# A change to a kernel

A Trainium2 kernel in raw Bass. Each change is traced through the code before it is run; then its result is given, and at the end why.

## The inputs

From the reference program:

~~~python
kernel_name = 'mk_gps_d1_gnn_r8_0f00c7'
~~~

The reference program's inputs, by name, type and shape:

~~~text
x: float32 [1250, 512]
src: int32 [20000]
dst: int32 [20000]
L0_gnn_W: float32 [512, 512]
L0_gnn_b: float32 [512]
L0_mix_Wq: float32 [512, 512]
L0_mix_bq: float32 [512]
L0_mix_Wk: float32 [512, 512]
L0_mix_bk: float32 [512]
L0_mix_Wv: float32 [512, 512]
L0_mix_bv: float32 [512]
L0_mix_Wo: float32 [512, 512]
L0_mix_bo: float32 [512]
L0_ffn_Wq: float32 [512, 512]
L0_ffn_Wgate: float32 [512, 4]
L0_ffn_Wk: float32 [512, 512]
L0_ffn_Wv: float32 [512, 512]
L0_ffn_Wb: float32 [512, 8]
L0_ffn_Wa: float32 [512, 8]
L0_ffn_A_log: float32 [8]
L0_ffn_dt_bias: float32 [8]
L0_ffn_Wg: float32 [512, 512]
L0_ffn_o_norm_weight: float32 [64]
L0_ffn_Wo: float32 [512, 512]
~~~

## The kernel

This version passes the check below. Parts that the changes do not touch are left out, as marked.

~~~python
import concourse.bass as bass
from concourse import mybir
from contextlib import ExitStack
import numpy as np
N, D, H, DH = 1250, 512, 8, 64
P = 125
NT = N // P
KC = D // 128
NE = 20000
EPP = NE // P
E = 4
SLOTS = 2 * N
CL = 64
SCH = 2 * CL
NSC = -(-SLOTS // SCH)
PSLOTS = NSC * SCH
NCK = 2 * NSC
HB = H // 2
HW2 = HB * DH
# ... lines 20 to 70 left out
    same = a[:, None] // CL == a[None, :] // CL
# ... lines 72 to 79 left out
def gps_layer(nc, d, out):
# ... lines 81 to 85 left out
    with ctx:
# ... lines 87 to 93 left out
        o_slots = nc.dram_tensor("o_slots", [PSLOTS + DUMP, D], f32, kind="Internal").ap()
# ... lines 95 to 122 left out
        onorm = sb("onorm", [P, DH])
# ... lines 124 to 152 left out
        seen = big[0:P, NB * EPP:2 * NB * EPP].rearrange("p (b j) -> p b j", b=NB)
# ... lines 154 to 184 left out
        alike = masks[:, (3 + LEVELS) * CL + 128:(3 + LEVELS) * CL + 256]
        lg = sb("lg", [P, NT, E + 2 * H])
        rt = tA[0:P, :, :].rearrange("p a n -> p (a n)")[:, 0:10 * NT * H].rearrange("p (a t h) -> p a t h", a=10, t=NT)
        sc = sb("sc", [P, E, NT])
        rk = sb("rk", [P, E, NT])
        sel = sb("sel", [P, E, NT])
        pos = sb("pos", [P, E, NT])
        tots = sb("tots", [P, E * NT])
        offs = sb("offs", [P, E * NT])
        one40 = sb("one40", [P, E * NT])
        fst = sb("fst", [P, E, NT])
        c_pos = sb("c_pos", [P, 2, NT])
        c_w = sb("c_w", [P, 2, NT])
        c_m = sb("c_m", [P, 2, NT])
        c_f = sb("c_f", [P, 2, NT])
        c_t = sb("c_t", [P, 2, NT])
        sp_t = sb("sp_t", [P, 4, NT])
        posi = sb("posi", [128, 2, NT], i32)
        gb = sb("gb", [128, NT, 2, 2 * H])
        nrm = sb("nrm", [128, 4, 2 * H])
        bet = sb("bet", [128, NCK, HB])
        bdec = sb("bdec", [128, NCK, HB])
        gtot = sb("gtot", [128, NCK, HB])
        stepT = sb("stepT", [128, 3, CL])
        headT = sb("headT", [128, 3, CL])
        gamT = sb("gamT", [128, 3, CL])
        pairs16 = sb("pairs16", [128, CL], f16)
        zpad = zeros16[0:PSLOTS - SLOTS, :].bitcast(f32)
        state = sb("state", [128, 2, HB, DH])
        sdec = big[:, 18 * D:18 * D + HW2].rearrange("p (j e) -> p j e", e=DH)
        xTu = xT[:, :, :].rearrange("p k n -> p (k n)")
        Wu = W[:, 0:4, :, :].rearrange("p w k n -> p (w k n)")
        def unit(buf, n):
            return buf[:, n * D:(n + 1) * D].rearrange("p (a n) -> p a n", n=CL)
        def half_unit(buf, n):
            return buf[:, n * D // 2:(n + 1) * D // 2].bitcast(f16).rearrange("p (a n) -> p a n", n=CL)
        tAu, tBu, tCu = (t[:, :, :].rearrange("p a n -> p (a n)") for t in (tA, tB, tC))
        ot = [big[:, s * D:(s + 1) * D].rearrange("p (c n) -> p c n", c=2) for s in range(2)]
        xnu = xn[:, :, :].rearrange("p a n -> p (a n)")
        arow = [unit(rows_all, s) for s in range(2)]
        grow = [unit(rows_all, 2 + s) for s in range(2)]
        EBS = [unit(rows_all, 4 + s) for s in range(2)]
        EB = [unit(xnu, s) for s in range(2)]
        qkn = [big[:, (10 + 2 * s) * D:(12 + 2 * s) * D] for s in range(2)]
        kp = [unit(big, 14 + s) for s in range(2)]
        vp = [unit(big, 16 + s) for s in range(2)]
        kqF = [buf[:, n * D:(n + 2) * D].rearrange("p (a w n) -> p a w n", w=2, n=CL) for buf, n in ((big, 22), (xTu, 0))]
        kF, qF = ([f[:, :, w, :] for f in kqF] for w in range(2))
        kG = [[unit(xTu, 2 + 2 * p + s) for s in range(2)] for p in range(2)]
        AT = [unit(big, 21), xTu[:, 3 * (N + 3) + 1:3 * (N + 3) + 1 + D].rearrange("p (a n) -> p a n", n=CL)]
        kD = [[unit(Wu, 2 * p + s) for s in range(2)] for p in range(2)]
        qG = [[unit(Wu, 4 + 2 * p + s) for s in range(2)] for p in range(2)]
        PT = [[unit(Wu, 8 + 2 * p + s) for s in range(2)] for p in range(2)]
        TF = [[unit(big, 8 + 11 * p + s) for s in range(2)] for p in range(2)]
        lateT = [gbp[:, :, :].rearrange("p c n -> p (c n)"), iota[:, :].bitcast(f32)] + [xT[:, k, LATE * P:N] for k in (2, 3)]
        T0, TT, RES = (unit(big, 2 + n) for n in range(3))
        RES16, FIX16 = (half_unit(big, 4 + n) for n in range(2))
        AT16 = [half_unit(tAu, s) for s in range(2)]
        B16 = [[half_unit(tAu, 2 + s) for s in range(2)], [half_unit(big, 14 + s) for s in range(2)]]
        TM = [tBu[:, s * D:(s + 1) * D].bitcast(f16).rearrange("p (a w n) -> p a w n", w=2, n=CL) for s in range(2)]
        TT16, MT16 = ([m[:, :, w, :] for m in TM] for w in range(2))
        yv = [tCu[:, c * HW2:(c + 1) * HW2].rearrange("p (j e) -> p j e", e=DH) for c in range(2)]
        zt = [tCu[:, D + c * HW2:D + (c + 1) * HW2].rearrange("p (j e) -> p j e", e=DH) for c in range(2)]
        MB, TB, TTB, DA, DB = (0, 1), (2, 4), (3, 5), 6, 7
        bank = ctx.enter_context(nc.psum_tensor("bank", [128, 8, 512], f32))
        S = {n: sem(n) for n in (
            "consts_loaded", "ident_loaded", "edges_loaded", "bias_loaded", "small_loaded",
            "eps_added", "rstd_done", "xn_done", "xT_psum", "xT_done", "iota_loaded",
            "k_psum", "relu_step", "k_exp", "k_done", "v_psum", "v_done", "kv_psum", "kv_done", "bq_ready",
            "q_psum", "q_exp", "q_done", "den_psum", "den_done", "den_stored", "share_loaded", "q_scaled", "ks_ready", "fold_psum", "fold_done",
            "h_psum", "h_done", "mix_psum", "mix_done", "filled", "onehots_done", "cells_done", "sort_oh", "sort_used", "sorted", "rounds_done", "off_psum", "round_step", "scalars", "onehots_used", "count_done", "counted", "loops_added", "deg_psum", "deg_rows_loaded", "pool_added", "deg_final", "dinv_done", "hs_done", "agg_psum", "agg_sum", "agg_done",
            "logit_psum", "gate_step", "gate_exp", "pos_psum", "pos_ready",
            "f_psum", "f_act", "ss_done", "rn_done", "rows_done",
            "gb_loaded", "gb_ready", "step_exp", "rows_made", "decay_psum", "decay_exp", "scal_done",
            "slot_rows_written",
# ... lines 260 to 266 stand in the diff
        W_loaded = [sem(f"W{i}_loaded") for i in range(5)]
        gathered = [sem(f"gathered{b}") for b in range(4)]
        out_stored = [sem(f"out_stored{b}") for b in range(2)]
        arow_loaded, grow_loaded, qk_loaded, kp_loaded, vp_loaded, o_stored = (
            [sem(f"{n}{s}") for s in range(2)] for n in ("arow_loaded", "grow_loaded", "qk_loaded", "kp_loaded", "vp_loaded", "o_stored"))
        x_loaded = [sem(f"x_loaded{g}") for g in range(2)]
        block = ctx.enter_context(nc.Block())
        class Step:
            def __init__(self, eng, s, base=0):
                self.eng, self.s, self.n, self.base = eng, s, 0, base
            def __call__(self, ins):
                self.n += 1
                ins.then_inc(self.s, 1)
                self.eng.wait_ge(self.s, self.base + self.n)
        def tt3(ap):
            return ap.rearrange("p (h e) -> p h e", e=DH)
        def bc(ap, n):
            return ap.unsqueeze(2).broadcast_to([ap.shape[0], ap.shape[1], n])
        def bm(ap, n):
            return ap.unsqueeze(1).broadcast_to([ap.shape[0], n, ap.shape[1]])
        def level_count(u, lv):
            return (LEVELS - 1) * u + lv
        def m_count(u, lv):
            return (FLIP - 1) * u + lv
        def b_count(u, lv):
            return (2 * LEVELS - FLIP - 1) * u + lv + max(lv - FLIP + 1, 0)
        def feature_count(t, w):
            if w == 3:
                return 3 * NT + t + 1 if t else 7
            return 3 * (NT - 2) + 2 + LAST_ROWS.index((t, w)) if t >= NT - 2 else 3 * t + w + (1 if t < 2 else 2)
        def feature_bank(t, w):
            return (5, 2, 3, 4)[t % 4] if w == 3 else 2 + w
        def head_bank(t):
            return (DA, DB)[t - EARLY]
        def settled(eng):
            eng.wait_ge(S["filled"], FILLS)
        def got(t, c):
            return big[:, (2 + 2 * t + c) * D:(3 + 2 * t + c) * D]
        def row_tile(t):
            return big[:, t % 8 * 3 * D:(t % 8 + 1) * 3 * D]
        def sort_after_q(u):
            return SORT_KV * (NT - SORT_FROM) + SB * min(2 * u, 8 + u)
        def aggregated(t):
            return rows_all[0:P, (t - 4) * D:(t - 3) * D] if t >= 4 else (tB, tC)[t // 2][0:P, t % 2, :]
        def last_sum(dve, V, t):
            dve.wait_ge(S["y_psum"], t + 1)
            if t >= 2:
                dve.wait_ge(out_stored[t % 2], 32 * (t // 2))
            V.tensor_tensor(tC[0:P, t % 2, :], bank[0:P, 6 + t % 2, :], x_all[:, t, :], ALU.add).then_inc(S["y_done"], 1)
        @block.sync
        def _(sp):
            for n, name in enumerate(("src", "dst")):
                sp.dma_start(ei[:, n, :], d[name].rearrange("(p j) -> p j", p=P)).then_inc(S["edges_loaded"], 16)
            def load_x(t):
                for p0, p1 in ((0, XR), (XR, P)):
                    sp.dma_start(x_all[p0:p1, t, :], d["x"][t * P + p0:t * P + p1, :]).then_inc(x_loaded[t // LB], 16)
            for t in range(LB):
                load_x(t)
            sp.dma_start(ident[:, :], d["ident"]).then_inc(S["ident_loaded"], 16)
            sp.dma_start(LT[:, :], d["tri"]).then_inc(S["ident_loaded"], 16)
            sp.dma_start(b_k, d["L0_mix_bk"].partition_broadcast(96)).then_inc(S["ident_loaded"], 16)
            sp.dma_start(b_v, d["L0_mix_bv"].unsqueeze(0)).then_inc(S["ident_loaded"], 16)
            sp.dma_start(b_o, d["L0_mix_bo"].partition_broadcast(P)).then_inc(S["ident_loaded"], 16)
            for n, name in enumerate(("L0_mix_Wk", "L0_mix_Wv")):
                sp.dma_start(W[:, n], d[name].rearrange("(k p) n -> p k n", p=128)).then_inc(W_loaded[n], 16)
            for t in range(LB, NT):
                load_x(t)
            sp.dma_start(iota[:, :], d["iota"]).then_inc(S["iota_loaded"], 16)
            sp.dma_start(b_q[:, :], d["L0_mix_bq"]).then_inc(S["iota_loaded"], 16)
            sp.dma_start(masks[:, :], d["masks"]).then_inc(S["consts_loaded"], 16)
            sp.dma_start(heads, d["heads"]).then_inc(S["consts_loaded"], 16)
            for n, name in ((2, "L0_mix_Wq"), (3, "L0_mix_Wo"), (4, "L0_gnn_W")):
                sp.dma_start(W[:, n], d[name].rearrange("(k p) n -> p k n", p=128)).then_inc(W_loaded[n], 16)
            sp.dma_start(b_g[:, :], d["L0_gnn_b"].partition_broadcast(P)).then_inc(S["bias_loaded"], 16)
            sp.dma_start(onorm[:, :], d["L0_ffn_o_norm_weight"].partition_broadcast(P)).then_inc(S["small_loaded"], 16)
            sp.dma_start(alog[:, :], d["L0_ffn_A_log"].partition_broadcast(P)).then_inc(S["small_loaded"], 16)
            sp.dma_start(dtb[:, :], d["L0_ffn_dt_bias"].partition_broadcast(P)).then_inc(S["small_loaded"], 16)
            sp.dma_start(wsm[:, :, :], d["wsmall"].rearrange("(k p) n -> p k n", p=128)).then_inc(S["small_loaded"], 16)
            for g, (_, tiles) in enumerate(SEGS):
                n = tiles * P
                rows = den_rows[8 * g:8 * g + 8, 0:n]
                sp.wait_ge(S["den_done"], g + 1)
                sp.dma_start(rows, rden[:, g % 2, 0:n]).then_inc(S["den_stored"], 16)
                sp.wait_ge(S["den_stored"], 16 * (g + 1))
                for b in range(2):
                    sp.dma_start(shares[g][CL * b:CL * b + CL, :, :],
                                 rows.rearrange("(c b) n -> b c n", b=2)[b].partition_broadcast(CL)).then_inc(S["share_loaded"], 16)
            for s in range(NT):
                sp.wait_ge(S["count_done"], 2 * s + 2)
                sp.dma_start(deg_rows[s:s + 1, :], cnt_r[P:OW, s * N:(s + 1) * N].bitcast(f32)).then_inc(S["deg_rows_loaded"], 16)
            sp.wait_ge(S["mix_psum"], NT)
            sp.wait_ge(S["deg_psum"], 1)
            for n, name in enumerate(("L0_ffn_Wq", "L0_ffn_Wk", "L0_ffn_Wv", "L0_ffn_Wg", "L0_ffn_Wo")):
                sp.dma_start(W[:, n], d[name].rearrange("(k p) n -> p k n", p=128)).then_inc(W_loaded[n], 16)
            sp.wait_ge(S["filled"], FILLS)
            pads = qkv_slots[SLOTS:PSLOTS, :]
            for b in range(6):
                sp.dma_start(pads[:, b * HW2:(b + 1) * HW2], zpad[:, :]).then_inc(S["slot_rows_written"], 16)
            sp.dma_start(gb_slots[SLOTS:PSLOTS, :], zpad[:, 0:2 * H]).then_inc(S["slot_rows_written"], 16)
            for b in range(2):
                sp.dma_start(o_slots[PSLOTS:PSLOTS + DUMP, b * HW2:(b + 1) * HW2], zpad[:, :]).then_inc(S["slot_rows_written"], 16)
            sp.wait_ge(S["slot_rows_written"], 16 * 9)
            sp.wait_ge(S["gb_scattered"], 16 * 2 * NT)
            for b in range(2):
                q = slice(CL * b, CL * b + CL)
                sp.dma_start(gbp[q, :, :], gb_slots[0:PSLOTS, :].rearrange("(c p) n -> p c n", p=CL)).then_inc(S["gb_loaded"], 16)
            sp.wait_ge(S["rows_made"], 2)
            for rws, tile in ((step_rows, stepT), (gam_rows, gamT)):
                sp.dma_start(rws[0:256, :].rearrange("(g p) n -> p g n", p=128), tile[:, 0:2, :]).then_inc(S["slot_rows_written"], 16)
                sp.dma_start(rws[256:NCK * H, :], tile[0:64, 2, :]).then_inc(S["slot_rows_written"], 16)
            sp.wait_ge(S["slot_rows_written"], 16 * 9 + 64)
            def load_rows(dst, rws, u, loaded):
                per = rws.rearrange("(u c b j) n -> u b c (j n)", c=2, b=2, j=HB)
                for b in range(2):
                    sp.dma_start(dst[CL * b:CL * b + CL, :, :].rearrange("p (c j) n -> p c (j n)", c=2),
                                 per[u, b].partition_broadcast(CL)).then_inc(loaded, 16)
# ... lines 383 to 390 stand in the diff
                    sp.dma_start(vp[u % 2][CL * b:CL * b + CL, :, :].rearrange("p (c j) n -> p c (j n)", c=2),
                                 per[u, b]).then_inc(vp_loaded[u % 2], 16)
            def load_qk(u, w):
                sp.dma_start(qkn[u % 2][:, w * D:(w + 1) * D], qkv_slots[u * SCH:(u + 1) * SCH, w * D:(w + 1) * D]).then_inc(qk_loaded[u % 2], 16)
            def store_o(u):
                sp.wait_ge(S["o_done"], 2 * u + 2)
                per = o_slots[0:PSLOTS, :].rearrange("(u c p) (b n) -> u b p c n", c=2, p=CL, b=2)
                for b in range(2):
                    sp.dma_start(per[u, b], ot[u % 2][CL * b:CL * b + CL, :, :]).then_inc(o_stored[u % 2], 16)
            for s in range(2):
                load_rows(arow[s], step_rows, s, arow_loaded[s])
            for s in range(2):
                load_rows(grow[s], gam_rows, s, grow_loaded[s])
            sp.wait_ge(S["first_scattered"], 64)
            sp.wait_ge(S["rest_scattered"], 32 * (NT - 2))
            for s in range(2):
                for w in (1, 0):
                    load_qk(s, w)
            for c in range(2):
                load_kp(0, c)
            for h in range(NSC + 3):
                if h + 2 < NSC:
                    sp.wait_ge(S["eb_done"], h + 1)
                    sp.wait_ge(S["kk_psum"], h + 1)
                    load_rows(arow[h % 2], step_rows, h + 2, arow_loaded[h % 2])
# ... lines 416 to 422 stand in the diff
                    sp.wait_ge(S["m_psum"], m_count(h, 1))
                    load_qk(h + 2, 0)
                if 1 <= h < NSC - 1:
                    sp.wait_ge(S["kd_done"], h)
                if 2 <= h < NSC - 1:
                    sp.wait_ge(S["s_psum"], 2 * h - 3)
                load_kp(h + 1, 0)
                if 1 <= h < NSC - 1:
                    sp.wait_ge(S["uu_psum"], h)
                load_kp(h + 1, 1)
                if h < NSC:
                    if h >= 2:
# ... lines 435 to 440 stand in the diff
                sp.wait_ge(S["y_done"], t + 1)
                for p0, p1 in ((0, XR), (XR, P)):
                    sp.dma_start(out[t * P + p0:t * P + p1, :], tC[p0:p1, t % 2, :]).then_inc(out_stored[t % 2], 16)
            for b in range(2):
                sp.wait_ge(out_stored[b], 32 * NT // 2)
            for s in range(2):
                sp.wait_ge(o_stored[s], 16 * NSC)
        @block.tensor
        def _(pe):
            mm = nc.tensor.matmul
            pe.wait_ge(S["ident_loaded"], 80)
            pe.wait_ge(S["filled"], FILLS)
            def transpose_row(n, t):
                i = n * NT + t
                pe.wait_ge(S["xn_done"], i + 1)
                if i >= 2:
                    pe.wait_ge(S["xT_done"], i - 1)
                for k in range(KC):
                    last = nc.tensor.transpose(bank[:, 6 + t % 2, k * P:(k + 1) * P],
                                               (xn[0:P, t % 2, :] if n else hs[:, t, :])[:, k * 128:(k + 1) * 128], ident[0:P, 0:P])
                last.then_inc(S["xT_psum"], 1)
            def project(dst, t, w, between=None, bias=None):
                for k in range(KC):
                    last = mm(dst, xT[:, k, t * P:(t + 1) * P], W[:, w, k, :], start=(k == 0), stop=(k == KC - 1 and bias is None))
                    if between is not None:
                        between(k)
                if bias is not None:
                    pe.wait_ge(S["filled"], FILLS + 1 + BIAS_STEPS)
                    last = mm(dst, third16[:, 0:P], bias, start=False, stop=True)
                return last
            def sort_step(i):
                pe.wait_ge(S["sort_oh"], i + 1)
                mm(bank[:, 7, 0:2 * SW], oh_row[:, i // SB % SR, i % SB, :], oh_col[:, i % (SR * SB), :, :].rearrange("p a n -> p (a n)"), start=False, stop=True,
                   skip_group_check=True).then_inc(S["sort_used"], 1)
            def count_step(g, j):
                i, b0 = g * SC + j, g % 3 * 2
                if j == 0:
                    if g == 2:
                        pe.wait_ge(S["mix_done"], 7)
                    if g >= 3:
                        pe.wait_ge(S["count_done"], g - 2)
                pe.wait_ge(S["onehots_done"], i + 1)
                for k, (t0, n) in enumerate(HCOLS):
                    last = mm(bank[0:OW, b0 + k, 0:n], oh_src[:, g % 2, j, :], oh_dst[:, i % WB, t0:t0 + n],
                              start=(j == 0), stop=(j == SC - 1))
                last.then_inc(S["onehots_used"], 1)
            def degrees(s):
                for t in range(NT):
                    last = mm(bank[0:P, 7, t:t + 1], cnt[:, s, t * P:(t + 1) * P], ones[0:P, 0:1], start=False, stop=True,
                              skip_group_check=True)
                return last
            def mix(t, b0):
                g = min(t // 4, 2)
                at = (t - SEGS[g][0]) * P
                for c in range(KC):
                    last = mm(bank[0:P, b0, :], qs[g][:, c, at:at + P], W[:, 3, c, :], start=(c == 0), stop=(c == KC - 1))
                last.then_inc(S["mix_psum"], 1)
            for t in range(LB):
                transpose_row(0, t)
            mm(bank[:, 4, :], zeros16[:, 0:128], zeros16[:, :], start=True, stop=True)
            def kv_sums(t):
                pe.wait_ge(S["k_done"], t + 1)
                pe.wait_ge(S["v_done"], t + 1)
                for c in range(KC):
                    last = mm(bank[:, 4, c * 128:(c + 1) * 128], xn[0:P, t % 2, c * 128:(c + 1) * 128],
                       tC[0:P, t % 2, c * 128:(c + 1) * 128], start=False, stop=True, skip_group_check=True)
                last.then_inc(S["kv_psum"], 1)
            pe.wait_ge(W_loaded[0], 16)
            for t in range(NT):
                pe.wait_ge(S["xT_done"], t + 1)
                i = SORT_KV * (t - SORT_FROM)
                if t >= 2:
                    pe.wait_ge(S["k_done"], t - 1)
                project(bank[0:P, t % 2, :], t, 0, (lambda k: sort_step(i + k)) if t >= SORT_FROM else None, b_k16).then_inc(S["k_psum"], 1)
                if t == 0:
# ... lines 516 to 537 left out
            def q_unit(u):
# ... lines 539 to 542 left out
                for k in range(KC):
                    last = mm(bank[:, u % 2, 0:n], W[:, 2, k, c * 128:(c + 1) * 128], xT[:, k, t0:t0 + n],
                              start=(k == 0), stop=(k == KC - 1))
                    per = (sort_after_q(u + 1) - sort_after_q(u)) // KC
                    for i in range(per):
                        sort_step(sort_after_q(u) + k * per + i)
# ... lines 549 to 608 left out
            def count_round(r):
# ... lines 610 to 615 left out
                with pe.Fori(0, NT) as i:
                    for p in range(2):
                        pe.wait_ge(S["count_done"], i * 2 + (r * NB + p - 1))
                        for j in range(SC):
                            pe.wait_ge(S["onehots_done"], i * (2 * SC) + (r * SW + p * SC + j + 1))
                            for k, (t0, n) in enumerate(HCOLS):
# ... lines 622 to 736 left out
            def products(b0, lhsT, rhs, start=lambda a: True):
                for a in range(8):
                    for b in range(2):
                        q = slice(CL * b, CL * b + CL)
# ... lines 741 to 743 left out
            def pair_of_banks(s, a):
                return bank[:, (TB, TTB)[a // HB][s], a % HB * 128:(a % HB + 1) * 128]
            def features(u):
# ... lines 747 to 750 left out
                for w, b0 in ((1, TB[s]), (0, TTB[s])):
                    to = bank[:, b0, :].rearrange("p (c j n) -> p c j n", c=2, j=HB)
                    for j in range(HB):
                        last = nc.tensor.transpose(to[:, :, j, :], qkn[s][:, w * D + j * 128:w * D + (j + 1) * 128], ident[:, :])
                last.then_inc(S["feat_psum"], 1)
            def key_products(u):
                s = u % 2
                pe.wait_ge(S["qF_done"], u + 1)
                for a in range(8):
                    for b in range(2):
                        q = slice(CL * b, CL * b + CL)
# ... lines 762 to 771 left out
            def level_up(u, lv):
# ... lines 773 to 778 left out
                for i in range(HB):
                    for c2 in range(2):
                        for b in range(2):
                            a, to = c2 * HB + i, (b + c2) % 2 if lv >= 2 else b
                            q = slice(CL * b, CL * b + CL)
# ... lines 784 to 807 left out
            def old_keys(c):
                u, c2 = c // 2, c % 2
                if c2 == 0:
                    pe.wait_ge(S["kg_done"], u + 1)
                pe.wait_ge(S["state_done"], c)
                for j in range(HB):
                    for b in range(2):
                        q = slice(CL * b, CL * b + CL)
                        last = mm(bank[q, DA, j * DH:(j + 1) * DH], kG[u // 2 % 2][u % 2][q, c2 * HB + j, :], state[q, c % 2, j, :],
                                  start=True, stop=True)
                last.then_inc(S["ks_psum"], 1)
            def solve(c):
# ... lines 820 to 822 left out
                pe.wait_ge(S["y_ready"], c + 1)
                for j in range(HB):
                    for b in range(2):
                        q = slice(CL * b, CL * b + CL)
                        last = mm(bank[q, DA, HW2 + j * DH:HW2 + (j + 1) * DH], TF[u // 2 % 2][u % 2][q, c2 * HB + j, :], yv[c % 2][q, j, :],
                                  start=True, stop=True)
                last.then_inc(S["z_psum"], 1)
            def state_part(c):
                u, c2 = c // 2, c % 2
                if c2 == 0:
                    pe.wait_ge(S["kd_done"], u + 1)
                pe.wait_ge(S["z_done"], c + 1)
                for j in range(HB):
                    for b in range(2):
                        q = slice(CL * b, CL * b + CL)
                        last = mm(bank[q, DA, j * DH:(j + 1) * DH], kD[u // 2 % 2][u % 2][q, c2 * HB + j, :], zt[c % 2][q, j, :],
                                  start=True, stop=True)
                last.then_inc(S["s_psum"], 1)
            def out_part(c):
                u, c2 = c // 2, c % 2
                if c2 == 0:
                    pe.wait_ge(S["qg_done"], u + 1)
# ... lines 845 to 847 left out
                for j in range(HB):
                    for b in range(2):
                        q = slice(CL * b, CL * b + CL)
                        mm(bank[q, DB, o0 + j * DH:o0 + (j + 1) * DH], qG[u // 2 % 2][u % 2][q, c2 * HB + j, :], state[q, c % 2, j, :],
                           start=True, stop=False)
                    for b in range(2):
                        q = slice(CL * b, CL * b + CL)
                        last = mm(bank[q, DB, o0 + j * DH:o0 + (j + 1) * DH], PT[u // 2 % 2][u % 2][q, c2 * HB + j, :], zt[c % 2][q, j, :],
# ... lines 856 to 928 left out
        def _(act):
# ... lines 930 to 968 left out
            for g in range(NB):
# ... lines 970 to 975 left out
                for k, (t0, n) in enumerate(HCOLS):
                    last = A(to[:, t0:t0 + n, p], bank[0:OW, g % 3 * 2 + k, 0:n], ACT.Copy)
                last.then_inc(S["count_done"], 1)
            def by_halves(b0, m):
                return bank[0:m, b0, :].rearrange("p (j b e) -> p b j e", b=2, e=DH)
            def feature_rows(t, w):
# ... lines 982 to 986 left out
                elif w == 2:
                    A(row_tile(t)[:, 2 * D:3 * D].rearrange("p (b j e) -> p b j e", b=2, e=DH), by_halves(2 + w, 128),
                      ACT.Silu).then_inc(S["f_act"], 1)
                else:
                    A(hs[:, t, :].rearrange("p (b j e) -> p b j e", b=2, e=DH), by_halves(feature_bank(t, 3), P),
# ... lines 992 to 1011 left out
            def decays():
# ... lines 1013 to 1017 left out
                for b0, to in ((7, bdec), (0, gtot)):
                    for b in range(2):
                        q = slice(CL * b, CL * b + CL)
                        last = A(to[q, :, :], bank[q, b0, 0:NCK * H].rearrange("p (c b j) -> p b c j", b=2, j=HB)[:, b], ACT.Exp)
# ... lines 1022 to 1042 left out
            def key_features(u):
                s = u % 2
                act.wait_ge(S["feat_psum"], u + 1)
                if u >= 2:
                    act.wait_ge(S["kg_done"], u - 1)
                    act.wait_ge(S["qg_done"], u - 1)
# ... lines 1049 to 1081 left out
            def keep_z(c):
                act.wait_ge(S["z_psum"], c + 1)
                if c >= 2:
                    act.wait_ge(S["o_psum"], c - 1)
                A(flat(zt[c % 2]), bank[:, DA, HW2:2 * HW2], ACT.Copy).then_inc(S["z_done"], 1)
# ... lines 1087 to 1098 left out
            def keep_gate(t, b0):
                act.wait_ge(S["f_psum"], feature_count(t, 3))
                A(hs[:, t, :].rearrange("p (b j e) -> p b j e", b=2, e=DH), by_halves(b0, P), ACT.Silu).then_inc(S["f_act"], 1)
# ... lines 1102 to 1159 left out
        def _(pool):
            G = nc.gpsimd
            for buf, value in ((ones, 1.0), (onesq, 1.0), (one40, 1.0), (zeros16, 0.0), (phalf, -0.5),
                               (state, 0.0), (goes_on, 1.0), (xT[:, :, N:], 0.0)):
                G.memset(buf[tuple(slice(None) for _ in buf.shape)], value).then_inc(S["filled"], 1)
            pool.wait_ge(S["filled"], FILLS)
            G.memset(goes_on.rearrange("p (b j) -> p b j", b=NB)[:, :, 0:1], 0.0).then_inc(S["filled"], 1)
            def rstd_of(n):
                g = slice(*GROUPS[n - 1])
                pool.wait_ge(S["eps_added"], n)
                G.tensor_tensor(rstd[:, g], mv[:, g, 1], phalf[0:P, 0:g.stop - g.start], ALU.pow).then_inc(S["rstd_done"], 1)
            def add_bias(t):
                G.tensor_tensor(x_all[:, t, :], x_all[:, t, :], b_o, ALU.add).then_inc(S["pool_added"], 1)
            split = Step(pool, S["filled"], FILLS + 1)
            split(G.memset(third16, 0.0))
            for p in (0, 32, 64):
                split(G.memset(third16[p:p + 1, :], 1.0))
            rstd_of(1)
            pool.wait_ge(S["ident_loaded"], 80)
            mid, low = slice(32, 64), slice(64, 96)
            split(G.tensor_copy(b_k16, b_k))
            split(G.tensor_tensor(b_k, b_k, b_k16, ALU.subtract))
            split(G.tensor_copy(b_k16[mid, :], b_k[mid, :]))
            split(G.tensor_copy(b_k16[low, :], b_k[low, :]))
            split(G.tensor_tensor(b_k[low, :], b_k[low, :], b_k16[low, :], ALU.subtract))
            split(G.tensor_copy(b_k16[low, :], b_k[low, :]))
            for t in range(LB):
                pool.wait_ge(S["xn_done"], t + 1)
                add_bias(t)
            rstd_of(2)
            for t in range(1, NT):
                pool.wait_ge(S["k_done"], t + 1)
                if t >= 2:
                    pool.wait_ge(S["pool_added"], LB + t - 1)
                G.tensor_tensor(k_sum, tC[0:P, 0, :] if t == 1 else k_sum, tC[0:P, t % 2, :], ALU.add).then_inc(S["pool_added"], 1)
            for t in range(NT):
                pool.wait_ge(S["count_done"], 2 * t + 2)
                v = cnt12[:, t, t * P:(t + 1) * P]
                G.tensor_tensor(v, v, ident[0:P, 0:P], ALU.add).then_inc(S["loops_added"], 1)
            pool.wait_ge(S["deg_final"], 1)
            G.tensor_tensor(dinv[:, :], deg[:, :], phalf[0:P, 0:NT], ALU.pow).then_inc(S["dinv_done"], 1)
            for t in range(LB, NT):
                pool.wait_ge(S["mix_done"], t + 1)
                add_bias(t)
            rstd_of(3)
            rstd_of(4)
            rstd_of(5)
            pool.wait_ge(S["pos_ready"], 1)
            def gates_out(t):
                for c in range(2):
                    G.indirect_dma_start(gb_slots, bass.IndirectOffsetOnAxis(ap=posi[:, c, t:t + 1], axis=0),
                                         gb[:, t, c, :], None).then_inc(S["gb_scattered"], 16)
            def rows_out(t):
                pool.wait_ge(S["rows_done"], t + 1)
                pool.wait_ge(S["f_act"], feature_count(t, 2))
                for c in range(2):
                    G.indirect_dma_start(qkv_slots, bass.IndirectOffsetOnAxis(ap=posi[:, c, t:t + 1], axis=0),
                                         row_tile(t), None).then_inc(S["first_scattered" if t < 2 else "rest_scattered"], 16)
            for t in range(NT):
                gates_out(t)
            for t in range(NT):
                rows_out(t)
            pool.wait_ge(S["scal_done"], 1)
            def sources(u):
                s = u % 2
                if u >= 2:
                    pool.wait_ge(S["at_done"], u - 1)
                G.tensor_tensor(EBS[s], bc(bet[:, 2 * u:2 * u + 2, :].rearrange("p c j -> p (c j)"), CL), bm(eye64, 8), ALU.mult).then_inc(S["src_built"], 1)
            def keep_strict(u):
                s = u % 2
                pool.wait_ge(S["eb_done"], u + 1)
                G.tensor_tensor(EBS[s], EB[s], bm(strict, 8), ALU.mult).then_inc(S["ebs_done"], 1)
            def old_state(c):
                u = c // 2
                if c:
                    pool.wait_ge(S["state_done"], c)
                G.tensor_tensor(sdec[:, :, :], state[:, c % 2, :, :], bc(gtot[:, c, :], DH), ALU.mult).then_inc(S["sdec_done"], 1)
            def add_eye(u):
                s = u % 2
                pool.wait_ge(S["t16_done"], u + 1)
                G.tensor_tensor(AT[s], AT[s], bm(eye64, 8), ALU.add).then_inc(S["ati_done"], 1)
            def decayed_keys(u):
                s, p = u % 2, u // 2 % 2
                pool.wait_ge(grow_loaded[u % 2], 32 * (u // 2 + 1))
                pool.wait_ge(S["kF_done"], u + 1)
                if u >= 4:
                    pool.wait_ge(S["ks_psum"], 2 * (u - 4) + 2)
                G.tensor_tensor(kG[p][s], kF[s], grow[s], ALU.mult).then_inc(S["kg_done"], 1)
            def decayed_queries(u):
                s, p = u % 2, u // 2 % 2
                pool.wait_ge(S["qF_done"], u + 1)
                if u >= 4:
                    pool.wait_ge(S["o_psum"], 2 * (u - 4) + 2)
# ... lines 1253 to 1262 stand in the diff
            def chunk_of(stage, h, k):
                if h >= 2:
                    stage(2 * (h - 2) + k)
            unit_of(sources, 0)
            unit_of(keep_strict, 0)
            for h in range(NSC + 2):
                chunk_of(old_state, h, 0)
                unit_of(decayed_keys, h)
                unit_of(sources, h + 1)
                unit_of(add_eye, h)
                unit_of(decayed_queries, h)
                chunk_of(old_state, h, 1)
                unit_of(closing_keys, h)
                unit_of(keep_strict, h + 1)
            for s in range(2):
                pool.wait_ge(o_stored[s], 16 * NSC)
            pool.wait_ge(S["state_done"], NCK)
            def fetch(t):
                if t >= 4:
                    pool.wait_ge(S["mixed"], t - 3)
                for c in range(2):
                    G.indirect_dma_start(got(t, c), None, o_slots,
                                         bass.IndirectOffsetOnAxis(ap=posi[:, c, t:t + 1], axis=0)).then_inc(gathered[t % 4], 16)
            def inverse_root(t):
                pool.wait_ge(S["f_ms"], t + 1)
                G.tensor_tensor(nrm[0:P, t % 4, 0:H], nrm[0:P, t % 4, 0:H], phalf[0:P, 0:H], ALU.pow).then_inc(S["rooted"], 1)
            for t in range(4):
                fetch(t)
            inverse_root(0)
            fetch(4)
            inverse_root(1)
            for t in range(5, NT):
                fetch(t)
        @block.vector
        def _(dve):
            V = nc.vector
            step = Step(dve, S["vec_order"])
            def norm_stats(n, t):
                step(V.bn_stats(stats[:, t, :], x_all[:, t, :]))
                for t0, t1 in GROUPS[2 * n:2 + 3 * n]:
                    if t == t1 - 1:
                        for s in range(t0, t1):
                            step(V.bn_aggr(mv[:, s, :], stats[:, s, :]))
                        V.tensor_scalar(mv[:, t0:t1, 1], mv[:, t0:t1, 1], 1e-5, None, ALU.add).then_inc(S["eps_added"], 1)
            def norm_rows(n, t):
                for i in range(2 * n, 2 + 3 * n):
                    if t == GROUPS[i][0]:
                        dve.wait_ge(S["rstd_done"], i + 1)
                if n:
                    dve.wait_ge(S["xT_psum"], n * NT + t - 1)
                V.tensor_scalar(xn[0:P, t % 2, :] if n else hs[:, t, :], x_all[:, t, :], mv[:, t, 0:1], rstd[:, t:t + 1],
                                ALU.subtract, ALU.mult).then_inc(S["xn_done"], 1)
            flat = lambda a: a.rearrange("p b j -> p (b j)")
            dve.wait_ge(S["edges_loaded"], 32)
            step(V.tensor_copy(ef[:, :, :], ei[:, :, :]))
            step(V.tensor_scalar(e_int, ef[:, 0, :], 8389.0, None, ALU.mult))
            step(V.tensor_scalar(e_int, e_int, 20, None, ALU.arith_shift_right))
            step(V.tensor_copy(e_bin, e_int))
            step(V.scalar_tensor_tensor(e_src, e_bin, float(-P), ef[:, 0, :], ALU.mult, ALU.add))
            step(V.tensor_scalar(e_src, e_src, 1.0, None, ALU.add))
            step(V.tensor_copy(e_int, ef[:, 1, :]))
            step(V.tensor_scalar(e_int, e_int, 1, None, ALU.arith_shift_right))
            step(V.tensor_scalar(e_dst, e_int, 1.0, None, ALU.add))
            step(V.scalar_tensor_tensor(e_q, e_dst, -2.0, ef[:, 1, :], ALU.mult, ALU.add))
            step(V.scalar_tensor_tensor(e_bin, e_bin, 2.0, e_q, ALU.mult, ALU.add))
            def places(s2):
                s2(V.tensor_copy(e_int, e_rank))
                s2(V.tensor_scalar(e_int, e_int, 7, None, ALU.arith_shift_right))
                s2(V.tensor_copy(e_q, e_int))
                s2(V.scalar_tensor_tensor(e_row, e_q, -128.0, e_rank, ALU.mult, ALU.add))
                s2(V.tensor_scalar(e_ok, e_rank, 0.0, None, ALU.is_ge))
                s2(V.scalar_tensor_tensor(e_ok, e_rank, float(PLACES), e_ok, ALU.is_lt, ALU.mult))
                s2(V.scalar_tensor_tensor(e_col, e_bin, float(SC), e_q, ALU.mult, ALU.add))
                s2(V.scalar_tensor_tensor(e_col, e_col, 2.0 * SC + 1.0, e_ok, ALU.add, ALU.mult))
                s2(V.tensor_scalar(e_col, e_col, -1.0, None, ALU.add))
                V.tensor_scalar(e_rank, e_rank, float(-PLACES), None, ALU.add).then_inc(S["round_step"], 1)
            def sort_four(m):
                if m >= SR:
                    dve.wait_ge(S["sort_used"], SB * (m - SR + 1))
                V.tensor_tensor(oh_row[:, m % SR, :, :], bm(iota[0:P, 0:128], SB), bc(e_row[:, SB * m:SB * m + SB], 128), ALU.is_equal)
# ... lines 1343 to 1374 left out
            spare, dump = slice(96, 128), nrm[96:128, 0, 0:1]
# ... lines 1376 to 1385 left out
            step(V.tensor_tensor(seen[:, :, :], seen[:, :, :], bc(off_pb, EPP), ALU.add))
# ... lines 1387 to 1432 left out
            for u in range(UNITS):
# ... lines 1434 to 1438 left out
                if u == 2:
# ... lines 1440 to 1443 left out
                    V.tensor_tensor(ksbd[:, :, :], own_head, bc(bank[:, 6, 0:KC], 8), ALU.mult).then_inc(S["kv_done"], 1)
# ... lines 1445 to 1458 left out
            def sources(g):
                if g >= 2:
                    dve.wait_ge(S["onehots_used"], (g - 1) * SC)
                V.tensor_tensor(oh_src[:, g % 2, :, 0:P], bm(iota[:, 0:P], SC), bc(srt[:, 0, g * SC:(g + 1) * SC], P), ALU.is_equal)
# ... lines 1463 to 1485 left out
            def count_round(r):
                places(Step(dve, S["round_step"], r * ROUND_STEPS))
                with dve.Fori(0, EPP // UC) as i:
# ... lines 1489 to 1493 left out
                    for u in range(UC):
                        if u % SB == 0:
                            dve.wait_ge(S["sort_used"], i * UC + (r * EPP + u - SB))
                            V.tensor_tensor(oh_row[:, u // SB % 2, :, :], bm(iota[0:P, 0:128], SB), bc(s_cols[:, 0, u:u + SB], 128), ALU.is_equal)
# ... lines 1498 to 1502 left out
                with dve.Fori(0, NT) as i:
                    for p in range(2):
# ... lines 1505 to 1509 left out
                        V.tensor_tensor(oh_src[:, p, :, :], bm(iota[:, 0:OW], SC), bc(s_tile[:, p, 0, :], OW), ALU.is_equal)
# ... lines 1511 to 1517 left out
                        for k, (t0, n) in enumerate(HCOLS):
# ... lines 1519 to 1587 left out
            V.tensor_tensor(rt[:, 0, :, 0:E], lg[:, :, 0:E], bc(sp_t[:, 0, :], E), ALU.subtract).then_inc(S["gate_exp"], 1)
# ... lines 1589 to 1637 left out
            for c in range(2):
                step(V.tensor_tensor(gb[0:P, :, c, 0:H], rt[:, 6, :, :], bc(c_m[:, c, :], H), ALU.mult))
                step(V.tensor_tensor(gb[0:P, :, c, 0:H], gb[0:P, :, c, 0:H], bc(c_f[:, c, :], H), ALU.add))
                step(V.tensor_tensor(gb[0:P, :, c, H:2 * H], rt[:, 8, :, :], bc(c_m[:, c, :], H), ALU.mult))
            V.tensor_copy(c_t[:, :, :], c_w[:, :, :]).then_inc(S["pos_ready"], 1)
            V.memset(stepT[:, :, :], 0.0).then_inc(S["step_exp"], 1)
            def gates_in():
                dve.wait_ge(S["gb_loaded"], 32)
                for b in range(2):
                    last = V.tensor_copy(gbg[:, :].rearrange("p (c b j) -> p b c j", b=2, j=HB)[:, b],
                                         gbp[:, :, 0:H].rearrange("p c (j b) -> p b c j", b=2)[:, b])
                last.then_inc(S["gb_ready"], 1)
                for b in range(2):
                    q = slice(CL * b, CL * b + CL)
                    step(V.tensor_copy(bet[q, :, :], gbp[q, :, H:2 * H].rearrange("p c (j b) -> p b c j", b=2)[:, b]))
                step(V.memset(headT[:, :, :], 0.0))
            def decay_rows():
# ... lines 1655 to 1660 left out
                V.tensor_tensor(bdec[:, :, :], bdec[:, :, :], bet[:, :, :], ALU.mult).then_inc(S["scal_done"], 1)
# ... lines 1662 to 1671 left out
            def unit_rows(t):
# ... lines 1673 to 1676 left out
                V.scalar_tensor_tensor(tt3(qk[:, 0:D]), tt3(qk[:, 0:D]), DH ** -0.5, bc(nrm[:, b, 0:H], DH), ALU.mult, ALU.mult)
                V.tensor_tensor(tt3(qk[:, D:2 * D]), tt3(qk[:, D:2 * D]), bc(nrm[:, b, H:2 * H], DH), ALU.mult).then_inc(S["rows_done"], 1)
# ... lines 1679 to 1689 left out
            pd = lambda o: bank[:, DA, o * HW2:(o + 1) * HW2].rearrange("p (j e) -> p j e", e=DH)
# ... lines 1691 to 1696 left out
                V.tensor_tensor_scan(flat(EB[s]), flat(arow[s]), flat(EBS[s]), 0.0, ALU.mult, ALU.add).then_inc(S["eb_done"], 1)
# ... lines 1698 to 1720 left out
            def level_b(u, lv):
# ... lines 1722 to 1725 left out
                else:
                    dve.wait_ge(S["tm_psum"], level_count(u, lv))
                    flipped = B16[(lv + 1) % 2][s]
                    V.tensor_tensor(by_bank(flipped), pk(s, 1), level[lv].unsqueeze(1).unsqueeze(1).broadcast_to([128, 2, HB, CL]),
# ... lines 1730 to 1740 left out
            def right_side(c):
                u = c // 2
                dve.wait_ge(vp_loaded[u % 2], 32 * (u // 2 + 1))
                dve.wait_ge(S["ks_psum"], c + 1)
                V.tensor_tensor(yv[c % 2], vp[u % 2][:, c % 2 * HB:(c % 2 + 1) * HB, :], pd(0), ALU.subtract).then_inc(S["y_ready"], 1)
            def new_state(c):
                dve.wait_ge(S["s_psum"], c + 1)
                dve.wait_ge(S["sdec_done"], c + 1)
# ... lines 1749 to 1783 left out
            def moments(t):
                dve.wait_ge(S["squared"], t + 1)
                step(V.tensor_reduce(nrm[0:P, t % 4, 0:H], tt3(got(t, 1)[0:P, :]), AX, ALU.add))
                V.tensor_scalar(nrm[0:P, t % 4, 0:H], nrm[0:P, t % 4, 0:H], 1.0 / DH, 1e-5, ALU.mult, ALU.add).then_inc(S["f_ms"], 1)
                step(V.tensor_tensor(got(t, 0)[0:P, :], got(t, 0)[0:P, :], hs[:, t, :], ALU.mult))
            def finish(t):
# ... lines 1790 to 1792 left out
                V.tensor_tensor(tt3(got(t, 0)[0:P, :]), tt3(got(t, 0)[0:P, :]), bc(nrm[0:P, t % 4, 0:H], DH),
# ... lines 1794 to 1817 left out
def kernel(**inputs):
# ... lines 1819 to 1825 left out
    a["L0_ffn_Wo"] = a["L0_ffn_Wo"].reshape(HB, 2, DH, D).transpose(1, 0, 2, 3).reshape(D, D)
# ... lines 1827 to 1837 left out
~~~

## The check

Each version is built for the chip and then run in the instruction-level simulator with its race detector on. The run must end, and the outputs must be finite and agree with the reference within bounds. A version can fail by a data race, a semaphore race, a deadlock, NaN or inf, wrong values, a read of memory that it has not written, or a refusal by the build. The simulator fills memory that was never written with NaN and refuses most reads of bytes that still belong to an earlier tile.

## Change 1, to the kernel above

~~~diff
--- before.py
+++ after.py
@@ -260,7 +260,7 @@
             "feat_psum", "kF_done", "qF_done", "src_built", "eb_done", "ebs_done", "kk_psum", "at_done",
             "at16_done", "ati_done", "pt_done", "t16_done", "m_psum", "b_done", "tm_psum", "tm_done", "t_psum", "tt_psum",
             "t_done", "tt_done", "res_psum", "res_done", "uu_psum", "uu_done", "tf_psum", "tf_done",
-            "kg_done", "qg_done", "kd_done", "ks_psum", "y_ready", "z_psum", "z_done", "s_psum", "sdec_done",
+            "kg_done", "qg_done", "kd_part", "kd_done", "ks_psum", "y_ready", "z_psum", "z_done", "s_psum", "sdec_done",
             "state_done", "o_psum", "o_done",
             "weighed", "mixed", "squared", "f_ms", "rooted", "f_gated", "fT_psum",
             "fT_done", "y_psum", "y_done", "ln_table", "gb_scattered", "first_scattered", "rest_scattered", "vec_order")}
@@ -383,8 +383,8 @@
             def load_kp(u, c):
                 per = qkv_slots[0:PSLOTS, D:2 * D].rearrange("(u c p) (j b n) -> u b p c j n", c=2, p=CL, b=2, n=DH)
                 if u < NSC:
-                    for b in range(2):
-                        sp.dma_start(kp[u % 2][CL * b:CL * b + CL, c * HB:(c + 1) * HB, :], per[u, b][:, c]).then_inc(kp_loaded[u % 2], 16)
+                    b = 1 - c
+                    sp.dma_start(kp[u % 2][CL * b:CL * b + CL, c * HB:(c + 1) * HB, :], per[u, b][:, c]).then_inc(kp_loaded[u % 2], 16)
             def load_vp(u):
                 per = qkv_slots[0:PSLOTS, 2 * D:3 * D].rearrange("(u c p) (b n) -> u b p c n", c=2, p=CL, b=2)
                 for b in range(2):
@@ -416,7 +416,6 @@
                     sp.wait_ge(S["feat_psum"], h + 1)
                     if h >= 1:
                         sp.wait_ge(S["t_psum"], h)
-                    load_qk(h + 2, 1)
                 if h >= 3:
                     store_o(h - 3)
                 if h + 2 < NSC:
@@ -435,6 +434,8 @@
                         sp.wait_ge(S["y_ready"], 2 * h - 2)
                     load_vp(h)
                 if h + 2 < NSC:
+                    sp.wait_ge(S["kd_done"], h + 1)
+                    load_qk(h + 2, 1)
                     sp.wait_ge(S["qg_done"], h + 1)
                     load_rows(grow[h % 2], gam_rows, h + 2, grow_loaded[h % 2])
             for t in range(NT):
@@ -1253,10 +1254,18 @@
                 G.tensor_tensor(qG[p][s], qF[s], grow[s], ALU.mult).then_inc(S["qg_done"], 1)
             def closing_keys(u):
                 s, p = u % 2, u // 2 % 2
-                pool.wait_ge(kp_loaded[u % 2], 64 * (u // 2 + 1))
+                pool.wait_ge(kp_loaded[u % 2], 32 * (u // 2 + 1))
                 if u >= 4:
                     pool.wait_ge(S["s_psum"], 2 * (u - 4) + 2)
-                G.tensor_tensor(kD[p][s], kp[s], bc(bdec[:, 2 * u:2 * u + 2, :].rearrange("p c j -> p (c j)"), CL), ALU.mult).then_inc(S["kd_done"], 1)
+                pool.wait_ge(S["qg_done"], u + 1)
+                for n, (b, c) in enumerate(((0, 0), (1, 1), (0, 1), (1, 0))):
+                    q, a = slice(CL * b, CL * b + CL), slice(c * HB, (c + 1) * HB)
+                    own = qkn[s][q, D:2 * D].rearrange("p (j b n) -> p j b n", b=2, n=DH)[:, :, b, :]
+                    if n:
+                        pool.wait_ge(S["kd_part"], 3 * u + n)
+                    G.tensor_tensor(kD[p][s][q, a, :], own if b == c else kp[s][q, a, :], bc(bdec[q, 2 * u + c, :], CL),
+                                    ALU.mult).then_inc(S["kd_part" if n < 3 else "kd_done"], 1)
+                pool.wait_ge(S["kd_done"], u + 1)
             def unit_of(stage, u, *lv):
                 if 0 <= u < NSC:
                     stage(u, *lv)
~~~

### Trace

1. Hunks in diff order.
 - Semaphore table: new name `kd_part`.
 - `load_kp(u, c)`: one DMA, `b = 1 - c`, instead of two; touches `kp`, `kp_loaded`.
 - Scan loop on SP: `load_qk(h + 2, 1)` leaves its place after the `feat_psum` and `t_psum` waits.
 - End of the SP iteration: a wait on `kd_done` at `h + 1`, then `load_qk(h + 2, 1)`, ahead of the `qg_done` wait.
 - `closing_keys`: `kp_loaded` target 64 becomes 32 per use; a `qg_done` wait is added; one product becomes four quarter products that read `qkn` or `kp`; `kd_part` chains them; a final `kd_done` wait.

2. Semaphore table. `NSC` = ceil(2500/128) = 20, so `kd_part` ends at 60. The Trainium skill gives 256 hardware semaphores per core, of which some are reserved. The printed lists, with the per-buffer arrays added, come to 155 names with `kd_part`, so one more likely fits as far as the printed lines show.

3. `load_kp` coverage. Does every quarter of `kp` that is still read get written? With c = 0 the DMA has b = 1: partitions 64..127, columns a = 0..3. With c = 1 it has b = 0: partitions 0..63, a = 4..7. The four products are (b,c) = (0,0), (1,1), (0,1), (1,0), and `own if b == c else kp[s][q, a, :]` takes `kp` only for (0,1), which is partitions 0..63 with a = 4..7, and for (1,0), which is partitions 64..127 with a = 0..3. These are exactly the two loaded quarters, so no unwritten quarter is read.

4. Count of `kp_loaded`. Each unit issues two DMAs of 16, so 32. Unit 0 waits 32 on array 0, unit 2 waits 64, unit 18 waits 320 = 32·10. All increments for unit u come before the wait target for u. Could a DMA of unit u+2 fill the count early? At SP trip h = u+1, `load_kp(h + 1, 0)` follows the wait on `kd_done` at h = u+1, which unit u gives only after its own wait. No mixing.

5. Does `own` hold the same values as the missing `kp` quarter? `load_qk` puts slot row u·128 + r in partition r of `qkn[u % 2]`, and chunk c occupies rows 64c..64c+63. For b = c, `q` is partitions 64c..64c+63, so partition 64c+p holds row (u, c, p), the row `per[u, b][:, c]` gave at partition 64b+p. Column order: `"p (j b n) -> p j b n"` over `D:2 * D`, 4·2·64 = 512, then `[:, :, b, :]`, the same split as the DRAM view in `load_kp`. The operand is [64, 4, 64] with element steps 128 and 1 along the partition; dim 0 alone carries partitions. `kD[p][s][q, a, :]` is [64, 4, 64], and `bc(bdec[q, 2 * u + c, :], CL)` is [64, 4] widened to [64, 4, 64], with index 2u+c matching the former "(c j)" flattening. All are SBUF operands of GpSimd on the same partitions. Values agree.

6. First read of `qkn` by GpSimd: who orders it after the load? `decayed_queries(u)` ran earlier on the same queue and waited `qF_done` at u+1. ACT's `key_features(u)` opens with a wait on `feat_psum` at u+1, which the PE raises after all transposes of both halves. These read `qkn`, so the load wait stands ahead of them; that wait is in the omitted head of `features`, and the passing transposes of both halves need it. The added `qg_done` wait at u+1 also holds GpSimd until its own earlier product completes. Pad rows of unit 19 (2500..2559) are zero-filled in `qkv_slots` before the loads. Read after write is ordered.

7. Overwrite of the key half of `qkn`. Formerly `feat_psum` at h+1 sufficed, as only the PE read it. Now GpSimd reads it too. `load_qk(h + 2, 1)` writes `qkn[h % 2]` after `kd_done` at h+1, meaning the last quarter of unit h. Does that one increment cover the two `own` quarters? Quarter n waits `kd_part` at 3u+n: unit 0 waits 1, 2, 3; unit 5 waits 16, 17, 18; unit 19 waits 58, 59, 60. Earlier units give exactly 3u, so the fourth product starts only after three completions of this unit. The Trainium skill says that consecutive Pool instructions do not order the eight cores; here the chain of waits holds each quarter until the one before it has completed on all of them. The PE's reads remain covered by the `feat_psum` wait higher in the same SP trip. Other writers of `big` units 10..13 between the features and the closing product: printed scan buffers are 0..4, 7..9, 14..23 (`half_unit(big, 14 + s)` is columns 7D..8D, not 14D). `got` reaches those units only after the scan loop. The race is closed on the printed buffers.

8. `kD` readers. `state_part` waits `kd_done` at u+1; by step 7 all four quarters are then complete. The reuse guard on `s_psum` at `2 * (u - 4) + 2` precedes the writes. Closed.

9. Order of the two halves on `qk_loaded`. The query half of unit h+2 is now issued before the key half. `features` has no wait inside its loop over w, and both halves add up to the same 32 per unit. The query DMA is still behind the unchanged `feat_psum` wait, so it cannot mix with unit h's count. No partial count is consumed by the printed loop.

10. Does the moved load make a cycle? Its predecessors on SP at trip h now include `kd_done` h, `s_psum` 2h−3, `uu_psum` h, `y_ready` 2h−2 and `kd_done` h+1.
 - Trip 0: `kd_done` 1 needs `closing_keys(0)`, which needs `kp_loaded[0]` at 32 (both loads precede the loop), the grow rows of unit 0 (loaded before), and `t16_done` 1 for `add_eye(0)`. Units 0 and 1 of `qkn` are loaded before the loop. None of these needs unit 2's keys by data.
 - Trip 5: `kd_done` 6 is the Pool's unit 5. It follows `old_state(7)`, which waits `state_done` 7. `y_ready` 8 on SP, already required at this trip for `load_vp(5)`, is chunk 7 and itself needs `ks_psum` 8 and so `state_done` 7. The new wait thus adds little beyond what SP already met there. `kp` for unit 5 was requested at trip 4.
 - Last: trip 17 loads unit 19 after `kd_done` 18; the Pool reaches unit 17 without unit 19. Trips 18 and on skip the block.

11. Could the PE place `features(h + 2)` in its queue ahead of work that `kd_done` h+1 needs? The PE's main order is left out. The printed constraints speak against it: `features(h + 2)` writes banks `TB[s]` and `TTB[s]`, which `pair_of_banks` also uses for unit h's levels. ACT's `key_features(h + 2)` must wait for `qg_done` h+1, unit h's product before its closing one. GpSimd places the chunk work 2h−4 and 2h−3 in the same trip h. Formerly SP also met `kd_done` h+1 in trip h+1 before `load_kp(h + 2, 0)`. No printed line shows a cycle, but this point rests partly on unseen order.

12. GpSimd's self-wait on `kd_done` at u+1 follows its own increment and needs nothing else, so it cannot block. Its targets run 1..20.

13. Weighing. Values, quarter coverage and both new semaphore counts agree. The riskiest new access is GpSimd's read of `qkn` keys against the reload; `sp.wait_ge(S["kd_done"], h + 1)` closes it. The residual risk is a deadlock if the omitted PE order issues the features of unit h+2 very early. The forecast is a pass.

Verdict before the run: it passes the check (chance of passing: 86 in 100).

### Result

The version passed the check. It also gave the right result on a Trainium2 chip.

## Why change 1 passed

A near version failed with a data race:

~~~text
RaceCondition: Serialization hazard (Pool instruction with Q7 core 0 reading SBUF partitions 64-79 then Pool instruction with Q7 core 4 reading SBUF partitions 64-79): the earlier instruction is Pool instruction #109 and engine Pool is only synchronized with Pool instructions through #108 when the current instruction issues; two Q7 cores both reading, or both writing, the same 16 SBUF partitions at the same time can corrupt data and hang the Pool engine (seen on trn2 hardware). Make the Pool engine wait for the earlier instruction's completion before it issues the current one.
Earlier instruction:
[cut]
~~~

From that version to this one:

~~~diff
--- before.py
+++ after.py
@@ -1266,4 +1266,5 @@
                     G.tensor_tensor(kD[p][s][q, a, :], own if b == c else kp[s][q, a, :], bc(bdec[q, 2 * u + c, :], CL),
                                     ALU.mult).then_inc(S["kd_part" if n < 3 else "kd_done"], 1)
+                pool.wait_ge(S["kd_done"], u + 1)
             def unit_of(stage, u, *lv):
                 if 0 <= u < NSC:
~~~

The easiest place to break is the exit of `closing_keys`. The deciding rule comes from the message: two Q7 cores must not both read, or both write, the same 16 SBUF partitions at once, whatever the bytes. Cores count from the operand's start partition. The fourth quarter, (b,c) = (1,0), starts at partition 64, so core 0 handles 64-79. A product over all 128 partitions gives 64-79 to core 4.

The near version lacks only the final `pool.wait_ge(S["kd_done"], u + 1)`. Its message has core 0 and then core 4 reading 64-79, with Pool synchronized through #108 but not #109. Likely #109 is the fourth quarter and #108 the third, which the `kd_part` wait at 3u+3 covers. The later reader is then likely `keep_strict(u + 1)`, next on the queue, whose `eb_done` wait says nothing about #109. The added line holds Pool until the fourth quarter completes.

Between quarters the start alternates 0, 64, 0, 64, and each `kd_part` wait separates them. On entry the first quarter starts at 0, so its cores keep the partitions they have in a full product. The earlier single `kD` product also started at 0, so no exit wait was needed there.

The `qkn` reload is ordered by `kd_done` on SP. The chip gave the right result.

The trace in hindsight. The forecast was right. Step 7 carried the `qkn` reload and the `kd_part` counts, and steps 3 and 5 the coverage and values. The reasons were incomplete: step 12 checked only that the final `kd_done` wait could not block, and no step asked which Q7 cores read partitions 64-79 before and after it. Step 7 cited unordered cores, but only to cover completion of the `own` reads. Steps 6, 9 and 11 rested partly on left-out lines: the load wait in `features` and the PE order. The result settles step 11's doubt about a deadlock for this run.

To carry over. When a full-partition GpSimd instruction is split into pieces starting at partition 0 and 64, check each neighbouring Pool pair, including the one after the last piece, for a completion wait, because the Q7 cores count from the operand's start partition.
